# A change to a kernel

A Trainium2 kernel in raw Bass. Each change is traced through the code before it is run; then its result is given, and at the end why.

## The inputs

From the reference program:

~~~python
kernel_name = 'mk_adj_preln_d2_adj_512_eabbc8'
_drawn_inputs = setup_inputs
def setup_inputs(seed: int = 0):
    np.random.seed(seed)
    _w = jnp.asarray
    def _rec_inputs():
        import jax
        import jax.numpy as jnp
        _gk = jax.random.key(seed)
        x = -0.0005207 + 1.001 * jax.random.normal(jax.random.fold_in(_gk, 1), (3327, 512), jnp.float32)
        _a = jax.random.bernoulli(jax.random.fold_in(_gk, 2), 0.00240457, (3327, 3327))
        adj = _a.astype(jnp.int32)
        return x, adj
    x, adj = _rec_inputs()
    def _L0_gnn_setup():
        import jax, jax.numpy as jnp
        import numpy as np
        ALPHA = 0.2
        NEG_INF = -9000000000000000.0
        N, IN_F, H, OUT_F = (4096, 512, 4, 128)
        key = jax.random.key(seed)
        ks = jax.random.split(key, 6)
        x = jax.random.normal(ks[0], (N, IN_F), dtype=jnp.float32)
        adj = jax.random.randint(ks[1], (N, N), 0, 2, dtype=jnp.int32)
        M = jax.random.uniform(ks[2], (N, N), dtype=jnp.float32)
        W = jax.random.normal(ks[3], (IN_F, H * OUT_F), dtype=jnp.float32) * (1.414 * (2.0 / (IN_F + H * OUT_F)) ** 0.5)
        a_self = jax.random.normal(ks[4], (1, H, OUT_F), dtype=jnp.float32) * 0.1
        a_neighs = jax.random.normal(ks[5], (1, H, OUT_F), dtype=jnp.float32) * 0.1
        return {'x': x, 'adj': adj, 'M': M, 'W': W, 'a_self': a_self, 'a_neighs': a_neighs}
    _L0_gnn_all = _L0_gnn_setup()
    _L0_gnn_in = {k: v for k, v in _L0_gnn_all.items() if k in ('W', 'a_self', 'a_neighs', )}
    del _L0_gnn_all
    def _L1_gnn_setup():
        import jax, jax.numpy as jnp
        import numpy as np
        key = jax.random.key(seed)
        kX, kA, k1, k2, k3, k4 = jax.random.split(key, 6)
        N, Cin, Cout = (8192, 512, 512)
        X = jax.random.normal(kX, (N, Cin), dtype=jnp.float32)
        A = jax.random.randint(kA, (N, N), 0, 2, dtype=jnp.int32)
        bound = 1.0 / np.sqrt(Cin)
        W_nb = jax.random.uniform(k1, (Cout, Cin), jnp.float32, -bound, bound)
        b_nb = jax.random.uniform(k2, (Cout,), jnp.float32, -bound, bound)
        W_line = jax.random.uniform(k3, (Cout, Cin), jnp.float32, -bound, bound)
        b_line = jax.random.uniform(k4, (Cout,), jnp.float32, -bound, bound)
        return {'X': X, 'A': A, 'W_nb': W_nb, 'b_nb': b_nb, 'W_line': W_line, 'b_line': b_line, 'neibor_num': 64}
    _L1_gnn_all = _L1_gnn_setup()
    _L1_gnn_in = {k: v for k, v in _L1_gnn_all.items() if k in ('W_nb', 'b_nb', 'W_line', 'b_line', )}
    del _L1_gnn_all
    return {
        "x": x,
        "adj": adj,
        "L0_gnn_W": _L0_gnn_in["W"],
        "L0_gnn_a_self": _L0_gnn_in["a_self"],
        "L0_gnn_a_neighs": _L0_gnn_in["a_neighs"],
        "L1_gnn_W_nb": _L1_gnn_in["W_nb"],
        "L1_gnn_b_nb": _L1_gnn_in["b_nb"],
        "L1_gnn_W_line": _L1_gnn_in["W_line"],
        "L1_gnn_b_line": _L1_gnn_in["b_line"],
    }
def setup_inputs(seed=0):
    import zlib
    import numpy as np
    out = dict(_drawn_inputs(seed))
    spreads = {}
    factors = {'L1_gnn_b_nb': 4.181, 'L1_gnn_b_line': 3.827}
    for name, (base, spread) in spreads.items():
        noise = np.random.default_rng([zlib.crc32(name.encode()), seed]).standard_normal(out[name].shape)
        drawn = base * np.exp(spread * noise) if base else spread * noise
        out[name] = jnp.asarray(drawn.astype(out[name].dtype))
    for name, factor in factors.items():
        out[name] = (out[name] * factor).astype(out[name].dtype)
    return out
~~~

## The kernel

This version passes the check below. Parts that the changes do not touch are left out, as marked.

~~~python
from contextlib import ExitStack
import concourse.bass as bass
from concourse import mybir
F32 = mybir.dt.float32
F16 = mybir.dt.float16
BF16 = mybir.dt.bfloat16
I32 = mybir.dt.int32
U16 = mybir.dt.uint16
U8 = mybir.dt.uint8
ALU = mybir.AluOpType
ACT = mybir.ActivationFunctionType
AX_X = mybir.AxisListType.X
ds = bass.ds
def gnn_two_layers(nc, x, adj, W, a_self, a_neighs, W_nb, b_nb, W_line, b_line, out):
    N, C = x.shape
    P = 128
    Q = -(-N // (2 * P))
    NT = 2 * Q
    NP = NT * P
    LAST = N // 2 - (Q - 1) * P
    KT = C // P
    H, FH = a_self.shape[1], a_self.shape[2]
    FA = FH + 1
    CW = Q * P
# ... lines 25 to 30 left out
    XS = 2048.0
    WS = 256.0
    YS = 128.0
    U_TOP = 100.0
    HALVES = 16
    HB = [7, 6]
# ... lines 37 to 39 left out
    UNITS = 2 * NT
# ... lines 41 to 46 left out
    def node_rows(m, i, s, c0, c1, a=0, b=P):
        if isinstance(i, int):
            first = 2 * P * i + s + 2 * a
            return m[first:first + 2 * (b - a) - 1:2, c0:c1]
        rows = m[s:s + 2 * P * (Q - s) - 1:2, c0:c1].rearrange("(q m) c -> q m c", m=P)
        return rows[ds(i, 1)].rearrange("q m c -> (q m) c")
# ... lines 53 to 58 left out
    with ExitStack() as ctx:
        def sb(name, shape, dt):
            return ctx.enter_context(nc.sbuf_tensor(name, shape, dt))
        def sem(name):
            return ctx.enter_context(nc.semaphore(name))
        adjT = sb("adjT", [P, Q, NP, 2], U8)
        adjT16 = adjT[:, :, :, :].rearrange("p q n b -> p q (n b)").bitcast(U16)
        slots = sb("slots", [P, H + 1, NT, FA], F32)
        flat_slots = slots[:, :, :, :].rearrange("p s t f -> p s (t f)")
        work = sb("work", [P, 6 * CW], F32)
        aux = sb("aux", [P, 6 * C], F32)
        def view(region, at, *shape, dt=F32):
            per = {F32: 1, I32: 1, F16: 2, U8: 4, BF16: 2}[dt]
            n = 1
            for k in shape:
                n *= k
            v = region[:, at:at + -(-n // per)].bitcast(dt)[:, 0:n]
            names = "abcd"[:len(shape)]
            return v.rearrange(f"p ({' '.join(names)}) -> p {' '.join(names)}", **dict(zip(names, shape)))
# ... lines 78 to 83 left out
        W16 = view(work, 4 * CW, 2, KT, C, dt=F16)
        hsum = view(work, 4 * CW + KT * C, C)
        R = view(work, 0, 2, CW)
        q = view(work, 2 * CW, 2, CW)
# ... lines 88 to 104 stand in the diff
        y16 = slots[:, :, :, 0:FH].bitcast(F16).rearrange("p s t (a f) -> p s t a f", a=2)
        hmean = sb("hmean", [P, C], F32)
        wa = sb("wa", [P, KT, 2 * H], F32)
        wa16 = sb("wa16", [P, 2, KT, 2 * H], F16)
        ident = sb("ident", [P, P], F32)
# ... lines 110 to 119 left out
        nbias = sb("nbias", [P, 2], F32)
# ... lines 121 to 126 left out
        r_i = sb("r_i", [P, H, NT], F32)
        Kj = sb("Kj", [P, H, NT], F32)
        nKj = r_i
        flag = sb("flag", [P, 1], I32)
# ... lines 131 to 136 stand in the diff
        TPB = 3
        NB = -(-Q // TPB)
        BANKS = [[2, 3, 4, 0, 1], [5, 6, 7, 0, 1]]
        OWN = 3
        def acc(c, m):
            return ps[:, BANKS[c][m // TPB], (m % TPB) * FA:(m % TPB + 1) * FA]
        def tile_of(a, L):
            return a[:, 0:H, ds(L, 1), 0:FH].rearrange("p h a f -> p h (a f)")
        def by_head(v):
            return v.rearrange("p (h f) -> p h f", h=H)
        s_x = [sem(f"x_loaded{s}") for s in range(2)]
# ... lines 148 to 163 left out
        s_hsum = sem("hsum_added")
# ... lines 165 to 170 left out
        s_hi = sem("hT_high_done")
# ... lines 172 to 174 left out
        s_g = sem("adj_half_transposed")
# ... lines 176 to 185 left out
        s_R = [sem(f"R_loaded{c}") for c in range(2)]
# ... lines 187 to 195 left out
        s_q = sem("q_ready")
        s_p = sem("p_ready")
        s_pe = sem("p_consumed")
        s_den = sem("den_done")
        s_rden = sem("rden_done")
        s_ev = sem("bank_copied")
# ... lines 202 to 204 left out
        c_scan = sem("c1_scan_done")
        c_dif = sem("c1_difference_done")
        c_keep = sem("c1_keep_done")
# ... lines 208 to 214 stand in the diff
        s_wtc = [sem("wT_high_done"), sem("wT_low_done")]
        s_x2 = [sem(f"x_again_loaded{s}") for s in range(2)]
        s_xo = sem("x_added")
        s_x1 = sem("x1_done")
        s_z = sem("z_product_done")
        s_yz = sem("y_product_done")
        s_yhi = sem("y_high_done")
        s_ylo = sem("y_low_done")
        s_zt = sem("z_biased")
# ... lines 224 to 228 left out
        s_dt = sem("mean_biased")
        s_dl = sem("mean_leaky")
        s_do = sem("out_tile_done")
# ... lines 232 to 237 stand in the diff
            for i in range(peel):
                for s in range(2):
                    body(i, s, i == 0 and s == 0, False)
            with eng.Fori(peel, end) as i:
                for s in range(2):
                    body(i, s, False, False)
            for i in range(end, stop):
                for s in range(2):
                    body(i, s, False, i == Q - 1 and s == 1)
        def early(i):
            return isinstance(i, int) and i == 0
        def is_last(i, s):
            return isinstance(i, int) and i == Q - 1 and s == 1
        def loaded(i, s):
            return HALVES * (Q - 1 + NR) if is_last(i, s) else i * HALVES + HALVES
        block = ctx.enter_context(nc.Block())
        @block.sync
# ... lines 255 to 261 stand in the diff
                    sp.dma_start(adj_i[r0:r1, c0:c1], node_rows(adj, i, b, c0, c1, r0, r1)) \
                      .then_inc(s_adj[g], HALVES)
            def stage_a(i, s, first, last):
# ... lines 265 to 297 left out
            sp.wait_ge(s_hsum, NT)
            sp.dma_start(w_nb_raw, W_nb.rearrange("(k p) n -> p k n", p=P)).then_inc(s_wnb, HALVES)
            with sp.Fori(1, Q - 1) as i:
                for g in range(2):
# ... lines 302 to 316 stand in the diff
                def c1(i, b, first, last):
                    if not first:
                        sp.wait_ge(c_scan, i * 2 + b)
                    if last:
                        sp.wait_ge(c_pad, 1)
                    for r0, r1 in ROWS if last else [(0, P)]:
# ... lines 323 to 330 stand in the diff
                    load_x(i, s, s_x2)
            in_pairs(sp, reload)
            sp.wait_ge(s_zt, NT)
            sp.wait_ge(s_yz, NT)
            for s in range(2):
                sp.wait_ge(s_zs[s], HALVES * Q)
            sp.dma_start(bnb, b_nb.rearrange("(a n) -> a n", a=1).to_broadcast([P, C])).then_inc(s_bnb, HALVES)
# ... lines 338 to 352 left out
        def _(pool):
# ... lines 354 to 362 left out
            nc.gpsimd.tensor_copy(ident_b[:, :], ident[:, :]).then_inc(s_const, 1)
            nc.gpsimd.memset(slots[:, 1:H + 1, :, FH:FA], 1.0).then_inc(s_const, 1)
            nc.gpsimd.memset(hsum, 0.0).then_inc(s_hs0, 1)
            pool.wait_ge(s_hs0, 1)
            def sum_h(i, s, first, last):
# ... lines 368 to 374 stand in the diff
            pool.wait_ge(s_xpad, 1)
            sum_h(Q - 1, 0, False, False)
            sum_h(Q - 1, 1, False, True)
            pool.wait_ge(s_hsum, NT)
            nc.gpsimd.memset(adj8_b[:, N:NP], 0).then_inc(s_cpad, 1)
# ... lines 380 to 383 left out
            for g, (c0, c1) in enumerate(HC):
                pool.wait_ge(s_cast, UNITS - 3 + g)
                nc.gpsimd.memset(adj_i[P - 32:P, c0:c1], 0).then_inc(s_apad, 1)
                pool.wait_ge(s_apad, g + 1)
# ... lines 388 to 405 stand in the diff
                    pool.wait_ge(s_zs[s], i * HALVES)
                nc.gpsimd.tensor_tensor(by_head(zo[:, s, :]), by_head(zl[:, s, :]), tile_of(slots, i + s * Q),
                                        ALU.add).then_inc(s_zo, 1)
            def stage_c2(i, s, first, last):
                if has_nxt2(i) and not is_last(*nxt(i, s)) and not (isinstance(i, int) and i == Q - 2 and s == 1):
# ... lines 411 to 418 stand in the diff
        def _(act):
            def std_(i, s, base):
                act.wait_ge(s_mv, i * 2 + s + (base + 1))
                nc.scalar.activation(std[:, s:s + 1], cvar[:, s:s + 1], ACT.Sqrt, bias=eps[:, 0:1],
                                     scale=1.0 / C).then_inc(s_std, 1)
            def relu(i, s, base, src, semaphores):
                t = i * 2 + s
                act.wait_ge(s_coef, t + (base + 1))
# ... lines 427 to 433 stand in the diff
                c0, c1 = HC[g]
                if is_last(i, b):
                    act.wait_ge(s_adj[g], HALVES * (2 * Q - 1 + NR))
                else:
                    act.wait_ge(s_adj[g], i * HALVES + (b * Q + 1) * HALVES)
                if b or not early(i):
                    act.wait_ge(s_g, u - 1)
                nc.scalar.activation(dst[:, c0:c1], adj_i[:, c0:c1], ACT.Copy, scale=float(EDGE),
                                     accum_out=cnt2[:, ds(i + b * Q, 1), g]).then_inc(s_cast, 1)
            def hT_high(i, s, base):
                t = i * 2 + s
# ... lines 445 to 451 stand in the diff
            def stage_a(i, s, first, last):
                hT_high(i, s, 0)
# ... lines 454 to 473 left out
            nc.scalar.activation(hsum16[:, 0, :, :], ps[:, 1, :].rearrange("p (k n) -> p k n", k=KT), ACT.Copy,
                                 scale=XS / N).then_inc(s_hsh, 1)
# ... lines 476 to 482 left out
            def q_step(h, c, i, s, first=False):
                L = i + s * Q
                if not first:
                    act.wait_ge(s_p, h * (2 * NT) + i * 2 + (c * NT + s - 1))
                nc.scalar.activation(q[:, s, :], R[:, c, :], ACT.Relu,
                                     bias=nKj[:, ds(h, 1), ds(L, 1)].rearrange("p a b -> p (a b)"),
                                     scale=Fj[:, ds(h, 1), ds(L, 1)].rearrange("p a b -> p (a b)")).then_inc(s_q, 1)
# ... lines 490 to 497 left out
            for s in range(2):
                q_step(0, 0, Q - 1, s)
                cast(Q - 1, s, 1, adj8_b)
            act.wait_ge(s_R[1], HALVES)
# ... lines 502 to 548 stand in the diff
                nc.scalar.activation(keep16[:, s, :, :].rearrange("p (q b) i -> p q i b", b=2),
                                     adjT[:, :, ds((i + s * Q) * P, P), :], ACT.Copy, scale=1.0 / KEEP) \
                  .then_inc(s_k16, 1)
            in_pairs(act, to16)
        @block.vector
        def _(dve):
            def variance(i, s, base, src):
                t = i * 2 + s
                if base == 0:
                    dve.wait_ge(s_x[s], loaded(i, s))
                nc.vector.bn_stats(stats[:, s, :], src(i, s)).then_inc(s_bn, 1)
                dve.wait_ge(s_bn, t + (base + 1))
                if base or not early(i):
                    dve.wait_ge(s_hn, t + (base - 1))
                nc.vector.tensor_tensor(both[:, s, :], stats[:, s, 1:3], stats[:, s, 4:6], ALU.add)
                nc.vector.tensor_tensor(gap[:, s, 0:1], stats[:, s, 1:2], stats[:, s, 4:5], ALU.subtract) \
                  .then_inc(s_gap, 1)
                dve.wait_ge(s_gap, t + (base + 1))
                nc.vector.scalar_tensor_tensor(out=gap[:, s, 1:2], in0=gap[:, s, 0:1], scalar=C / 4,
                                               in1=gap[:, s, 0:1], op0=ALU.mult, op1=ALU.mult).then_inc(s_gap2, 1)
                dve.wait_ge(s_gap2, t + (base + 1))
                nc.vector.tensor_tensor(cvar[:, s:s + 1], both[:, s, 1:2], gap[:, s, 1:2], ALU.add).then_inc(s_mv, 1)
            def coefs(i, s, base):
                t = i * 2 + s
                dve.wait_ge(s_std, t + (base + 1))
                nc.vector.reciprocal(rstd[:, s:s + 1], std[:, s:s + 1]).then_inc(s_rstd, 1)
                dve.wait_ge(s_rstd, t + (base + 1))
                nc.vector.scalar_tensor_tensor(out=nbias[:, s:s + 1], in0=both[:, s, 0:1], scalar=-0.5,
                                               in1=rstd[:, s:s + 1], op0=ALU.mult, op1=ALU.mult).then_inc(s_coef, 1)
            def copy_half(i, g, b, offset, of, to):
                dve.wait_ge(of, i * 2 + (offset + g + 1))
                nc.vector.tensor_copy(adjT16[:, HS[g]:HS[g] + HB[g], ds((i + b * Q) * P, P)],
# ... lines 581 to 587 stand in the diff
                L = i + s * Q
                nc.vector.tensor_scalar(tile_of(slots[:, 1:H + 1], L), by_head(ps[:, 2 + s, :]), 1.0 / (XS * WS), None,
                                        ALU.mult)
                nc.vector.tensor_scalar(sn[:, :, ds(L, 1)].rearrange("p h a -> p (h a)"), ps[:, 4 + s, 0:2 * H],
                                        1.0 / (XS * WS), None, ALU.mult).then_inc(s_hev, 1)
# ... lines 593 to 645 left out
            def p_step(h, c, i, s, first=False):
                step = h * (2 * NT) + i * 2 + (c * NT + s)
                dve.wait_ge(s_q, step + 1)
                if not first:
                    dve.wait_ge(s_pe, step - 1)
                nc.vector.scalar_tensor_tensor(out=Pt[:, s, :], in0=q[:, s, :],
                                               scalar=Kj[:, ds(h, 1), ds(i + s * Q, 1)].rearrange("p a b -> p (a b)"),
                                               in1=adjT[:, ds(i, 1), c * CW:(c + 1) * CW, s].rearrange("p a n -> p (a n)"),
                                               op0=ALU.add, op1=ALU.mult).then_inc(s_p, 1)
# ... lines 655 to 669 left out
            def denominators(h, c):
# ... lines 671 to 679 left out
                for m0, m1 in ((FULL, FULL + TPB), (FULL + TPB, Q)):
                    bank = BANKS[c][m0 // TPB]
# ... lines 682 to 686 left out
                nc.vector.reciprocal(den[:, 0:Q], den[:, 0:Q]).then_inc(s_rden, 1)
                dve.wait_ge(s_rden, rnd + 1)
            def normalise(h, c, b):
                for m in range(b * TPB, min(b * TPB + TPB, Q)):
                    ins = nc.vector.tensor_scalar(
# ... lines 692 to 698 stand in the diff
                    for b in range(OWN, NB):
                        normalise(*before, b)
                p_step(h, c, 0, 1, first=with_adj)
                if with_adj:
                    copy_half(0, 0, 1, UNITS_A, s_g, s_gev)
                if before is not None:
                    normalise(*before, 0)
                for s in range(2):
                    p_step(h, c, 1, s)
                    if with_adj:
# ... lines 709 to 715 stand in the diff
                            copy_half(*prv(i, s), 1, UNITS_A, s_g, s_gev)
                if with_adj:
                    copy_half(Q - 1, 1, 1, UNITS_A, s_g, s_gev)
                    counts()
                    dve.wait_ge(s_gev, UNITS)
                    dve.wait_ge(s_cn, 6)
            dve.wait_ge(s_hmc, 1)
            dve.wait_ge(s_gev, UNITS_A)
            round_(0, 0, None, with_adj=True)
            round_(0, 1, (0, 0))
# ... lines 726 to 740 stand in the diff
                def c1(i, b, first, last):
                    t = i * 2 + b
                    dve.wait_ge(c_adjs, HALVES * (NT - 1 + NR) if last else i * (2 * HALVES) + (b + 1) * HALVES)
                    if not first:
# ... lines 745 to 748 left out
                    if not first:
                        dve.wait_ge(c_g, t * 2)
                    nc.vector.tensor_tensor(c_keep8[:, 0:N], count[:, 1:N + 1], count[:, 0:N],
                                            ALU.subtract).then_inc(c_dif, 1)
                    dve.wait_ge(c_dif, t + 1)
                    nc.vector.tensor_scalar(c_keep8[:, 0:N], c_keep8[:, 0:N], float(EDGE), None,
                                            ALU.mult).then_inc(c_keep, 1)
# ... lines 756 to 789 stand in the diff
                    dve.wait_ge(s_zo, i * 2 + s - 1)
                nc.vector.scalar_tensor_tensor(out=zl[:, s, :], in0=zt[:, s, :], scalar=SLOPE, in1=zt[:, s, :],
                                               op0=ALU.mult, op1=ALU.max).then_inc(s_zl, 1)
# ... lines 793 to 799 stand in the diff
                    coefs(i + 1, s, LN_A)
# ... lines 801 to 810 stand in the diff
                y_low(Q - 1, s)
            dve.wait_ge(s_bnb, HALVES)
            def stage_d(i, s, first, last):
                t = i * 2 + s
                L = i + s * Q
# ... lines 816 to 825 left out
                nc.vector.scalar_tensor_tensor(out=do[:, s, :], in0=dl[:, s, :], scalar=some[:, ds(L, 1)],
                                               in1=zin[:, s, :], op0=ALU.mult, op1=ALU.add).then_inc(s_do, 1)
            in_pairs(dve, stage_d)
        @block.tensor
        def _(pe):
            def transposes(i, s, base):
# ... lines 832 to 844 stand in the diff
                u = i * 2 + (g + b * UNITS_A)
                pe.wait_ge(s_cast, u + 1)
                if b or not early(i):
                    pe.wait_ge(s_gev, u - 1)
                half(g, src).then_inc(s_g, 1)
            def split_product(dst, x_hi, x_lo, w_hi, w_lo, k):
                nc.tensor.matmul(dst, x_hi, w_hi, start=(k == 0), stop=False)
                nc.tensor.matmul(dst, x_hi, w_lo, start=False, stop=False)
                return nc.tensor.matmul(dst, x_lo, w_hi, start=False, stop=(k == KT - 1))
            def product(i, s):
                t = i * 2 + s
                pe.wait_ge(s_lo, t + 1)
# ... lines 857 to 863 stand in the diff
            def stage_a(i, s, first, last):
                transposes(i, s, 0)
                if not first:
# ... lines 867 to 874 left out
            for k in range(KT):
                ins = nc.tensor.matmul(ps[:, 1, k * P:(k + 1) * P], hsum[:, k * P:(k + 1) * P], ones[:, :],
# ... lines 877 to 883 left out
            for k in range(KT):
                ins = split_product(ps[:, 2, :], hsum16[:, 0, k, :], hsum16[:, 1, k, :], W16[:, 0, k, :],
# ... lines 886 to 888 left out
            def step(h, c, i, s):
                fst, lst = early(i) and s == 0, is_last(i, s)
                pe.wait_ge(s_p, h * (2 * NT) + i * 2 + (c * NT + s + 1))
                for m in range(Q):
                    if fst and m == OWN * TPB and not (early(h) and c == 0):
                        pe.wait_ge(s_ev, h * (2 * NB) + ((c - 1) * NB + NB - OWN))
                    ins = nc.tensor.matmul(acc(c, m), Pt[:, s, m * P:(m + 1) * P],
# ... lines 896 to 916 stand in the diff
                def c1(i, b, first, last):
                    t = i * 2 + b
                    for g in range(2):
# ... lines 920 to 938 stand in the diff
                if not early(i):
                    pe.wait_ge(s_zt, t - 1)
                for w in (1, 0):
# ... lines 942 to 953 stand in the diff
            products(Q - 1, 1)
            pe.wait_ge(s_ylo, NT)
            def stage_d(i, s, first, last):
# ... lines 957 to 959 left out
                for j in range(NT):
                    for part in range(2):
                        ins = nc.tensor.matmul(ps[:, s, :], keep16[:, s, j, :], y16[:, 0:H, j // 2 + j % 2 * Q, part, :],
# ... lines 963 to 982 left out
~~~

## The check

Each version is built for the chip and then run in the instruction-level simulator with its race detector on. The run must end, and the outputs must be finite and agree with the reference within bounds. A version can fail by a data race, a semaphore race, a deadlock, NaN or inf, wrong values, a read of memory that it has not written, or a refusal by the build. The simulator fills memory that was never written with NaN and refuses most reads of bytes that still belong to an earlier tile.

## Change 1, to the kernel above

~~~diff
--- before.py
+++ after.py
@@ -88,17 +88,29 @@
         Pt = view(work, 4 * CW, 2, CW)
         adj8_b = view(aux, 0, NP, dt=U8)
         w_nb_raw = view(aux, 2 * C, KT, C)
-        c_adj = view(work, 0, NP, dt=I32)
-        c_keep8 = view(work, NP, NP, dt=U8)
-        count = view(flat_slots[:, H, :], KT * C, NP + 4, dt=U8)
-        w_line_raw = view(flat_slots[:, H, :], 0, KT, C)
-        wT16 = view(work, 0, 2, 2, KT, C, dt=F16)
-        at = 2 * KT * C
-        zt, zl, zo = (view(work, at + 2 * C * k, 2, C) for k in range(3))
-        bline = view(work, at + 6 * C, C)
+        w_line_raw = [view(aux, 0, KT, C // 2), view(work, 0, KT, C // 2)]
+        w_nb16 = view(aux, 2 * C, KT * KT, 2, P, dt=F16)
+        w_line16 = [view(aux, 0, KT * KT // 2, 2, P, dt=F16), view(work, 0, KT * KT // 2, 2, P, dt=F16)]
+        def w_raw(w, k, o):
+            if w == 0:
+                return w_nb_raw[:, o, k * P:(k + 1) * P]
+            return w_line_raw[k // 2][:, o, k % 2 * P:(k % 2 + 1) * P]
+        def w_part(w, part, k):
+            if w == 0:
+                return w_nb16[:, k:KT * KT:KT, part, :]
+            return w_line16[k // 2][:, k % 2:KT * KT // 2:2, part, :]
+        c_adj = view(work, 2 * CW, NP, dt=I32)
+        c_keep8 = view(work, 2 * CW + NP, NP, dt=U8)
+        count = view(flat_slots[:, H, :], 0, NP + 4, dt=U8)
+        x_c2 = [view(work, 2 * C, C), view(work, CW, C)]
+        bline = view(work, CW + C, C)
+        hn_c2 = view(work, 2 * CW, 2, C)
+        hT16_c2 = view(work, 2 * CW + 2 * C, 2, 2, C, dt=F16)
+        zt, zl, zo = (view(work, 4 * CW + 2 * C * k, 2, C) for k in range(3))
+        T_BANK, Y_BANK, Z_BANK = (2, 5), (3, 7), (4, 6)
         xb = view(aux, 0, 2, C)
-        hn = view(aux, 2 * C, 2, C)
-        hT16 = view(aux, 4 * C, 2, 2, C, dt=F16)
+        hn_a = view(aux, 2 * C, 2, C)
+        hT16_a = view(aux, 4 * C, 2, 2, C, dt=F16)
         keep16 = view(work, 0, 2, NT, P, dt=F16)
         zin, dt_, dl, do = (view(work, NP + 2 * C * k, 2, C) for k in range(4))
         bnb = view(work, NP + 8 * C, C)
@@ -131,6 +143,7 @@
         empty = sb("empty", [P, NT], F32)
         some = sb("some", [P, NT], F32)
         den = sb("den", [P, Q], F32)
+        spare = sb("spare", [P, 1], F32)
         ps = ctx.enter_context(nc.psum_tensor("ps", [P, 8, C], F32))
         psb = ps[:, :, :].bitcast(BF16)
         psw = ps[:, :, :].bitcast(U16)
@@ -208,7 +221,7 @@
         c_g = sem("c1_half_transposed")
         c_gev = sem("c1_half_copied")
         s_wnb = sem("w_nb_loaded")
-        s_wl = sem("w_line_loaded")
+        s_wl = [sem(f"w_line_half{k}_loaded") for k in range(2)]
         s_bl = sem("b_line_loaded")
         s_bnb = sem("b_nb_loaded")
         s_wt = sem("w_transposed")
@@ -232,6 +245,17 @@
         s_zin = [sem(f"z_loaded{s}") for s in range(2)]
         s_out = [sem(f"out_stored{s}") for s in range(2)]
         LN_A = NT
+        def ln_buffers(base, s):
+            if base == 0:
+                return hn_a[:, s, :], hT16_a[:, s, :, :], ps[:, s, :]
+            return hn_c2[:, s, :], hT16_c2[:, s, :, :], ps[:, T_BANK[s], :]
+        LATE = Q - 4
+        W_ROWS = [(0, k) for k in range(KT)] + [(1, k) for k in range(KT)]
+        def w_row_at(c, t):
+            g = t - 2 * LATE + (KT + 2) * c
+            return g if 0 <= t - 2 * LATE and g < (KT + 2 if c == 0 else 2 * KT) else None
+        def w_bank(g):
+            return 5 + g % 3 if g < KT + 2 else 2 + g - (KT + 2)
         STEPS = H * 2 * NT
         def in_pairs(eng, body, stop=Q, peel=1):
             end = stop - peel if stop == Q else stop
@@ -255,7 +279,8 @@
         def _(sp):
             def load_x(i, s, semaphore):
                 for a, b in ROWS if is_last(i, s) else [(0, P)]:
-                    sp.dma_start(xb[a:b, s, :], node_rows(x, i, s, 0, C, a, b)).then_inc(semaphore[s], HALVES)
+                    dst = xb[a:b, s, :] if semaphore is s_x else x_c2[s][a:b, :]
+                    sp.dma_start(dst, node_rows(x, i, s, 0, C, a, b)).then_inc(semaphore[s], HALVES)
             def load_adj(i, b, g):
                 c0, c1 = HC[g]
                 for r0, r1 in ROWS if is_last(i, b) else [(0, P)]:
@@ -302,15 +327,22 @@
                     stage_b_adj(i, g)
             for g in range(2):
                 stage_b_adj(Q - 1, g)
+            def load_w_line(half):
+                sp.dma_start(w_line_raw[half], W_line[:, half * (C // 2):(half + 1) * (C // 2)]
+                             .rearrange("(o p) n -> p o n", p=P)).then_inc(s_wl[half], HALVES)
+            sp.wait_ge(s_g, UNITS)
+            load_w_line(0)
             with sp.Fori(1, H) as h:
                 for c in range(2):
                     sp.wait_ge(s_q, (h * 2 + (c - 1)) * NT)
                     load_r(h, c)
-            sp.wait_ge(s_g, UNITS)
+            sp.wait_ge(s_q, (2 * H - 1) * NT)
+            load_w_line(1)
             load_x(0, 0, s_x2)
+            sp.wait_ge(s_q, 2 * H * NT)
             load_x(0, 1, s_x2)
-            sp.wait_ge(s_pe, STEPS)
-            sp.dma_start(w_line_raw, W_line.rearrange("(k p) n -> p k n", p=P)).then_inc(s_wl, HALVES)
+            sp.dma_start(bline, b_line.rearrange("(a n) -> a n", a=1).to_broadcast([P, C])).then_inc(s_bl, HALVES)
+            sp.wait_ge(s_p, STEPS)
             sp.wait_ge(s_flag, 1)
             many = sp.value_load(flag[0:1, 0:1], min_val=0, max_val=1)
             with sp.If(many > 0):
@@ -323,8 +355,6 @@
                         sp.dma_start(c_adj[r0:r1, 0:N], node_rows(adj, i, b, 0, N, r0, r1)).then_inc(c_adjs, HALVES)
                 in_pairs(sp, c1)
                 sp.wait_ge(c_gev, UNITS)
-            sp.wait_ge(s_ev, H * 2 * NB)
-            sp.dma_start(bline, b_line.rearrange("(a n) -> a n", a=1).to_broadcast([P, C])).then_inc(s_bl, HALVES)
             def reload(i, s, first, last):
                 if not early(i):
                     sp.wait_ge(s_xo, i * 2 + s - 1)
@@ -368,7 +398,7 @@
                 pool.wait_ge(s_hn, i * 2 + s + 1)
                 if not first:
                     pool.wait_ge(s_hsum, i * 2 + s)
-                nc.gpsimd.tensor_tensor(hsum, hsum, hn[:, s, :], ALU.add).then_inc(s_hsum, 1)
+                nc.gpsimd.tensor_tensor(hsum, hsum, hn_a[:, s, :], ALU.add).then_inc(s_hsum, 1)
             in_pairs(pool, sum_h, stop=Q - 1)
             pool.wait_ge(s_hsum, NT - 2)
             nc.gpsimd.memset(xb[P - 32:P, 1, :], 0.0).then_inc(s_xpad, 1)
@@ -388,18 +418,18 @@
             pool.wait_ge(s_ctop, 1)
             nc.gpsimd.partition_all_reduce(topa[:, H:H + 1], top[:, H:H + 1], P, bass.bass_isa.ReduceOp.max) \
               .then_inc(s_ctopa, 1)
-            pool.wait_ge(s_pe, STEPS)
-            pool.wait_ge(s_ev, H * 2 * NB)
+            def add_x(i, s):
+                pool.wait_ge(s_x2[s], loaded(i, s))
+                o = tile_of(slots, i + s * Q)
+                nc.gpsimd.tensor_tensor(o, by_head(x_c2[s]), o, ALU.add).then_inc(s_xo, 1)
+            pool.wait_ge(s_ev, (2 * H - 1) * NB)
+            add_x(0, 0)
             pool.wait_ge(s_flag, 1)
             many = pool.value_load(flag[0:1, 0:1], min_val=0, max_val=1)
             with pool.If(many > 0):
                 pool.wait_ge(c_scan, NT - 1)
                 nc.gpsimd.memset(c_adj[P - 32:P, :], 0).then_inc(c_pad, 1)
                 pool.wait_ge(c_gev, UNITS)
-            def add_x(i, s):
-                pool.wait_ge(s_x2[s], loaded(i, s))
-                o = tile_of(slots, i + s * Q)
-                nc.gpsimd.tensor_tensor(o, by_head(xb[:, s, :]), o, ALU.add).then_inc(s_xo, 1)
             def add_z(i, s):
                 pool.wait_ge(s_zl, i * 2 + s + 1)
                 if not early(i):
@@ -411,8 +441,10 @@
                     add_x(*nxt(i + 1, s))
                 if not first:
                     add_z(*prv(i, s))
-            for t in range(3):
-                add_x(t // 2, t % 2)
+            pool.wait_ge(s_ev, (2 * H - 1) * NB + 1)
+            add_x(0, 1)
+            add_x(1, 0)
+            pool.wait_ge(s_ev, 2 * H * NB)
             in_pairs(pool, stage_c2, peel=2)
             add_z(Q - 1, 1)
         @block.scalar
@@ -427,7 +459,7 @@
                 if not early(i):
                     for sm, v in semaphores:
                         act.wait_ge(sm, t + (v - 1))
-                nc.scalar.activation(by_head(hn[:, s, :]), src(i, s), ACT.Relu, bias=nbias[:, s:s + 1],
+                nc.scalar.activation(by_head(ln_buffers(base, s)[0]), src(i, s), ACT.Relu, bias=nbias[:, s:s + 1],
                                      scale=rstd[:, s:s + 1]).then_inc(s_hn, 1)
             def cast(i, g, b, dst):
                 u = i * 2 + g + b * UNITS_A
@@ -445,7 +477,8 @@
                 act.wait_ge(s_xT, t + (base + 1))
                 if not early(i):
                     act.wait_ge(s_mm if base == 0 else s_yz, t - 1)
-                nc.scalar.activation(hT16[:, s, 0, :], ps[:, s, :], ACT.Copy, scale=XS).then_inc(s_hi, 1)
+                _, hT16, bank = ln_buffers(base, s)
+                nc.scalar.activation(hT16[:, 0, :], bank, ACT.Copy, scale=XS).then_inc(s_hi, 1)
             def x_src(i, s):
                 return by_head(xb[:, s, :])
             a_used = [(s_xT, 0), (s_hsum, 0)]
@@ -502,47 +535,57 @@
             with act.Fori(0, Q) as i:
                 for s in range(2):
                     q_step(0, 1, i, s)
-            with act.Fori(1, H) as h:
+            with act.Fori(1, H - 1) as h:
                 for c in range(2):
                     act.wait_ge(s_R[c], h * HALVES + HALVES)
                     with act.Fori(0, Q) as i:
                         for s in range(2):
                             q_step(h, c, i, s)
-            act.wait_ge(s_pe, STEPS)
-            act.wait_ge(s_ev, H * 2 * NB)
+            for c in range(2):
+                act.wait_ge(s_R[c], H * HALVES)
+                with act.Fori(0, LATE) as i:
+                    for s in range(2):
+                        q_step(H - 1, c, i, s)
+                for t in range(2 * LATE, NT):
+                    q_step(H - 1, c, t // 2, t % 2)
+                    g = w_row_at(c, t - 2)
+                    if g is not None:
+                        act.wait_ge(s_wt, g + 1)
+                        nc.scalar.activation(w_part(W_ROWS[g][0], 0, W_ROWS[g][1]),
+                                             ps[:, w_bank(g), :].rearrange("p (o n) -> p o n", o=KT), ACT.Copy,
+                                             scale=WS).then_inc(s_wtc[0], 1)
+                    if c == 1 and t == NT - 2:
+                        std_(0, 0, LN_A)
             act.wait_ge(s_flag, 1)
             many = act.value_load(flag[0:1, 0:1], min_val=0, max_val=1)
             with act.If(many > 0):
                 act.wait_ge(c_gev, UNITS)
-            for k in range(KT):
-                for w in range(2):
-                    act.wait_ge(s_wt, 2 * k + w + 1)
-                    nc.scalar.activation(wT16[:, w, 0, k, :], ps[:, 2 * (k % 2) + w, :], ACT.Copy, scale=WS) \
-                      .then_inc(s_wtc[0], 1)
             def y_high(i, s):
                 act.wait_ge(s_yz, i * 2 + s + 1)
                 act.wait_ge(s_zo, i * 2 + s + 1)
                 act.dma_start(z_dram[ds((i + s * Q) * P, P), :], zo[:, s, :]).then_inc(s_zs[s], HALVES)
                 nc.scalar.activation(y16[:, 0:H, ds(i + s * Q, 1), 0, :].rearrange("p h a f -> p h (a f)"),
-                                     by_head(ps[:, 2 + s, :]), ACT.Copy, scale=YS / (XS * WS)).then_inc(s_yhi, 1)
+                                     by_head(ps[:, Y_BANK[s], :]), ACT.Copy, scale=YS / (XS * WS)).then_inc(s_yhi, 1)
             def x1_src(i, s):
                 return tile_of(slots, i + s * Q)
             def stage_c2(i, s, first, last):
-                hT_high(i, s, LN_A)
+                if not first:
+                    hT_high(i, s, LN_A)
                 if not early(i):
                     y_high(i - 1, s)
                 if has_nxt2(i):
                     std_(i + 1, s, LN_A)
                 if not last:
                     relu(*nxt(i, s), LN_A, x1_src, [(s_xT, LN_A)])
-            act.wait_ge(s_wt, 2 * KT)
-            std_(0, 0, LN_A)
+            act.wait_ge(s_p, STEPS)
             relu(0, 0, LN_A, x1_src, [(s_xT, LN_A)])
+            hT_high(0, 0, LN_A)
             std_(0, 1, LN_A)
             in_pairs(act, stage_c2, peel=2)
             for s in range(2):
                 y_high(Q - 1, s)
             act.wait_ge(s_yz, NT)
+            act.wait_ge(s_zt, NT)
             def to16(i, s, first, last):
                 if not early(i):
                     act.wait_ge(s_nb, i * 2 + s - 1)
@@ -581,7 +624,8 @@
                                       psw[:, 6 + g, 0:HB[g] * P].rearrange("p (j i) -> p j i", i=P)).then_inc(to, 1)
             def hT_low(i, s, base):
                 dve.wait_ge(s_hi, i * 2 + s + (base + 1))
-                nc.vector.scalar_tensor_tensor(out=hT16[:, s, 1, :], in0=ps[:, s, :], scalar=XS, in1=hT16[:, s, 0, :],
+                _, hT16, bank = ln_buffers(base, s)
+                nc.vector.scalar_tensor_tensor(out=hT16[:, 1, :], in0=bank, scalar=XS, in1=hT16[:, 0, :],
                                                op0=ALU.mult, op1=ALU.subtract).then_inc(s_lo, 1)
             def copy_h(i, s):
                 dve.wait_ge(s_mm, i * 2 + s + 1)
@@ -692,7 +736,30 @@
                         slots[:, ds(h, 1), c * Q + m, 0:FH].rearrange("p a f -> p (a f)"),
                         acc(c, m)[:, 0:FH], den[:, m:m + 1], None, ALU.mult)
                 ins.then_inc(s_ev, 1)
-            def round_(h, c, before, with_adj=False):
+            def w_low(g):
+                dve.wait_ge(s_wtc[0], g + 1)
+                w, k = W_ROWS[g]
+                nc.vector.scalar_tensor_tensor(out=w_part(w, 1, k),
+                                               in0=ps[:, w_bank(g), :].rearrange("p (o n) -> p o n", o=KT), scalar=WS,
+                                               in1=w_part(w, 0, k), op0=ALU.mult, op1=ALU.subtract) \
+                  .then_inc(s_wtc[1], 1)
+            def x1_variance(i, s):
+                dve.wait_ge(s_xo, i * 2 + s + 1)
+                o = tile_of(slots, i + s * Q)
+                nc.vector.scalar_tensor_tensor(out=o, in0=by_head(hmean[:, :]), scalar=empty[:, ds(i + s * Q, 1)], in1=o,
+                                               op0=ALU.mult, op1=ALU.add).then_inc(s_x1, 1)
+                dve.wait_ge(s_x1, i * 2 + s + 1)
+                nc.vector.memset(spare[:, :], 0.0)
+                variance(i, s, LN_A, lambda i, s: tile_of(slots, i + s * Q))
+            def last_head_round(c):
+                for t in range(2 * LATE, NT):
+                    p_step(H - 1, c, t // 2, t % 2)
+                    g = w_row_at(c, t - 1)
+                    if g is not None:
+                        w_low(g)
+                    if c == 1 and t == NT - 4:
+                        x1_variance(0, 0)
+            def round_(h, c, before, with_adj=False, until=Q):
                 p_step(h, c, 0, 0, first=with_adj)
                 if before is not None:
                     denominators(*before)
@@ -709,7 +776,7 @@
                         copy_half(*prv(1, s), 1, UNITS_A, s_g, s_gev)
                     if before is not None:
                         normalise(*before, 1 + s)
-                with dve.Fori(2, Q) as i:
+                with dve.Fori(2, until) as i:
                     for s in range(2):
                         p_step(h, c, i, s)
                         if with_adj:
@@ -726,15 +793,18 @@
             dve.wait_ge(s_ctopa, 1)
             nc.vector.tensor_scalar(flag[:, :], topa[:, H:H + 1], float(EDGE * NEIGH), None, ALU.is_gt) \
               .then_inc(s_flag, 1)
-            with dve.Fori(1, H) as h:
+            with dve.Fori(1, H - 1) as h:
                 round_(h, 0, (h - 1, 1))
                 round_(h, 1, (h, 0))
-            denominators(H - 1, 1)
-            for b in range(NB):
-                normalise(H - 1, 1, b)
+            round_(H - 1, 0, (H - 2, 1), until=LATE)
+            last_head_round(0)
+            round_(H - 1, 1, (H - 1, 0), until=LATE)
+            last_head_round(1)
+            coefs(0, 0, LN_A)
             dve.wait_ge(s_flag, 1)
             many = dve.value_load(flag[0:1, 0:1], min_val=0, max_val=1)
             with dve.If(many > 0):
+                dve.wait_ge(s_pe, STEPS)
                 nc.vector.memset(c_keep8[:, N:NP], 0).then_inc(c_zero, 1)
                 nc.vector.memset(count[:, 0:1], 0).then_inc(c_zero, 1)
                 dve.wait_ge(c_zero, 2)
@@ -756,34 +826,29 @@
                     for g in range(2):
                         dve.wait_ge(c_g, t * 2 + g + 1)
                         nc.vector.tensor_copy(adjT16[:, HS[g]:HS[g] + HB[g], ds((i + b * Q) * P, P)],
-                                              psw[:, 6 + g, 0:HB[g] * P].rearrange("p (j i) -> p j i", i=P)) \
+                                              psw[:, 2 + g, 0:HB[g] * P].rearrange("p (j i) -> p j i", i=P)) \
                           .then_inc(c_gev, 1)
                 in_pairs(dve, c1)
                 dve.wait_ge(c_gev, UNITS)
-            for k in range(KT):
-                for w in range(2):
-                    dve.wait_ge(s_wtc[0], 2 * k + w + 1)
-                    nc.vector.scalar_tensor_tensor(out=wT16[:, w, 1, k, :], in0=ps[:, 2 * (k % 2) + w, :], scalar=WS,
-                                                   in1=wT16[:, w, 0, k, :], op0=ALU.mult, op1=ALU.subtract) \
-                      .then_inc(s_wtc[1], 1)
-            def x1_variance(i, s):
-                dve.wait_ge(s_xo, i * 2 + s + 1)
-                o = tile_of(slots, i + s * Q)
-                nc.vector.scalar_tensor_tensor(out=o, in0=by_head(hmean[:, :]), scalar=empty[:, ds(i + s * Q, 1)], in1=o,
-                                               op0=ALU.mult, op1=ALU.add).then_inc(s_x1, 1)
-                dve.wait_ge(s_x1, i * 2 + s + 1)
-                nc.vector.memset(den[:, 0:1], 0.0)
-                variance(i, s, LN_A, lambda i, s: tile_of(slots, i + s * Q))
+            denominators(H - 1, 1)
+            normalise(H - 1, 1, 0)
+            hT_low(0, 0, LN_A)
+            normalise(H - 1, 1, 1)
+            normalise(H - 1, 1, 2)
+            x1_variance(0, 1)
+            for b in range(OWN, NB):
+                normalise(H - 1, 1, b)
+            coefs(0, 1, LN_A)
             def y_low(i, s):
                 dve.wait_ge(s_yhi, i * 2 + s + 1)
                 nc.vector.scalar_tensor_tensor(
                     out=y16[:, 0:H, ds(i + s * Q, 1), 1, :].rearrange("p h a f -> p h (a f)"),
-                    in0=by_head(ps[:, 2 + s, :]), scalar=YS / (XS * WS),
+                    in0=by_head(ps[:, Y_BANK[s], :]), scalar=YS / (XS * WS),
                     in1=y16[:, 0:H, ds(i + s * Q, 1), 0, :].rearrange("p h a f -> p h (a f)"),
                     op0=ALU.mult, op1=ALU.subtract).then_inc(s_ylo, 1)
             def leaky_z(i, s):
                 dve.wait_ge(s_z, i * 2 + s + 1)
-                nc.vector.scalar_tensor_tensor(out=zt[:, s, :], in0=ps[:, 4 + s, :], scalar=1.0 / (XS * WS), in1=bline,
+                nc.vector.scalar_tensor_tensor(out=zt[:, s, :], in0=ps[:, Z_BANK[s], :], scalar=1.0 / (XS * WS), in1=bline,
                                                op0=ALU.mult, op1=ALU.add).then_inc(s_zt, 1)
                 dve.wait_ge(s_zt, i * 2 + s + 1)
                 if not early(i):
@@ -793,7 +858,8 @@
             def stage_c2(i, s, first, last):
                 if has_nxt2(i):
                     x1_variance(i + 1, s)
-                hT_low(i, s, LN_A)
+                if not first:
+                    hT_low(i, s, LN_A)
                 if not early(i):
                     y_low(i - 1, s)
                 if has_nxt2(i):
@@ -801,10 +867,6 @@
                 if not first:
                     leaky_z(*prv(i, s))
             dve.wait_ge(s_bl, HALVES)
-            x1_variance(0, 0)
-            coefs(0, 0, LN_A)
-            x1_variance(0, 1)
-            coefs(0, 1, LN_A)
             in_pairs(dve, stage_c2, peel=2)
             leaky_z(Q - 1, 1)
             for s in range(2):
@@ -832,13 +894,14 @@
                 pe.wait_ge(s_hn, i * 2 + s + (base + 1))
                 if not early(i):
                     pe.wait_ge(s_lo, i * 2 + s + (base - 1))
+                hn, _, bank = ln_buffers(base, s)
                 for k in range(KT):
-                    ins = nc.tensor.transpose(ps[:, s, k * P:(k + 1) * P], hn[:, s, k * P:(k + 1) * P], ident[:, :])
+                    ins = nc.tensor.transpose(bank[:, k * P:(k + 1) * P], hn[:, k * P:(k + 1) * P], ident[:, :])
                 ins.then_inc(s_xT, 1)
-            def half(g, src):
+            def half(g, src, bank=6):
                 for k in range(HB[g]):
                     j = HS[g] + k
-                    ins = nc.tensor.transpose(psb[:, 6 + g, k * P:(k + 1) * P],
+                    ins = nc.tensor.transpose(psb[:, bank + g, k * P:(k + 1) * P],
                                               src[:, j * 2 * P:(j + 1) * 2 * P].bitcast(BF16), ident_b[:, :])
                 return ins
             def adj_half(i, g, b, src):
@@ -857,7 +920,7 @@
                 if not early(i):
                     pe.wait_ge(s_hev, t - 1)
                 for k in range(KT):
-                    x_hi, x_lo = (hT16[:, s, part, k * P:(k + 1) * P] for part in range(2))
+                    x_hi, x_lo = (hT16_a[:, s, part, k * P:(k + 1) * P] for part in range(2))
                     split_product(ps[:, 2 + s, :], x_hi, x_lo, W16[:, 0, k, :], W16[:, 1, k, :], k)
                     ins = split_product(ps[:, 4 + s, 0:2 * H], x_hi, x_lo, wa16[:, 0, k, :], wa16[:, 1, k, :], k)
                 ins.then_inc(s_mm, 1)
@@ -896,21 +959,45 @@
                                            slots[:, ds(h + 1, 1), ds(i + s * Q, 1), :].rearrange("p a b f -> p (a b f)"),
                                            start=(fst and m % TPB == 0), stop=lst, skip_group_check=True)
                 ins.then_inc(s_pe, 1)
-            def round_(h, c, with_adj=False):
+            def round_(h, c, with_adj=False, with_w=False):
                 if not early(h):
                     pe.wait_ge(s_ev, h * (2 * NB) + (c - 1) * NB)
                 def both_steps(i, s, first, last):
                     if with_adj:
                         adj_half(i, s, 1, adj8_b)
                     step(h, c, i, s)
-                in_pairs(pe, both_steps)
+                if not with_w:
+                    in_pairs(pe, both_steps)
+                    return
+                for s in range(2):
+                    step(h, c, 0, s)
+                with pe.Fori(1, LATE) as i:
+                    for s in range(2):
+                        step(h, c, i, s)
+                for t in range(2 * LATE, NT):
+                    g = w_row_at(c, t)
+                    if g is not None:
+                        w_row(g)
+                    step(h, c, t // 2, t % 2)
+            def w_row(g):
+                w, k = W_ROWS[g]
+                if g >= 3:
+                    pe.wait_ge(s_wtc[1], g - 2)
+                for o in range(KT):
+                    ins = nc.tensor.transpose(ps[:, w_bank(g), o * P:(o + 1) * P], w_raw(w, k, o), ident[:, :])
+                ins.then_inc(s_wt, 1)
             round_(0, 0, with_adj=True)
             pe.wait_ge(s_gev, UNITS)
             round_(0, 1)
-            with pe.Fori(1, H) as h:
+            with pe.Fori(1, H - 1) as h:
                 for c in range(2):
                     round_(h, c)
-            pe.wait_ge(s_ev, H * 2 * NB)
+            pe.wait_ge(s_wnb, HALVES)
+            pe.wait_ge(s_wl[0], HALVES)
+            round_(H - 1, 0, with_w=True)
+            pe.wait_ge(s_wtc[1], KT + 2)
+            pe.wait_ge(s_wl[1], HALVES)
+            round_(H - 1, 1, with_w=True)
             pe.wait_ge(s_flag, 1)
             many = pe.value_load(flag[0:1, 0:1], min_val=0, max_val=1)
             with pe.If(many > 0):
@@ -920,19 +1007,9 @@
                         if not first:
                             pe.wait_ge(c_gev, t * 2 + g - 1)
                         pe.wait_ge(c_keep, t + 1)
-                        half(g, c_keep8).then_inc(c_g, 1)
+                        half(g, c_keep8, bank=2).then_inc(c_g, 1)
                 in_pairs(pe, c1)
                 pe.wait_ge(c_gev, UNITS)
-            pe.wait_ge(s_wnb, HALVES)
-            pe.wait_ge(s_wl, HALVES)
-            for k in range(KT):
-                for w, raw in enumerate((w_nb_raw, w_line_raw)):
-                    if k >= 2:
-                        pe.wait_ge(s_wtc[1], 2 * (k - 2) + w + 1)
-                    for o in range(KT):
-                        ins = nc.tensor.transpose(ps[:, 2 * (k % 2) + w, o * P:(o + 1) * P],
-                                                  raw[:, o, k * P:(k + 1) * P], ident[:, :])
-                    ins.then_inc(s_wt, 1)
             def products(i, s):
                 t = i * 2 + s
                 pe.wait_ge(s_lo, t + (LN_A + 1))
@@ -942,12 +1019,17 @@
                     if w == 0 and not early(i):
                         pe.wait_ge(s_ylo, t - 1)
                     for k in range(KT):
-                        ins = split_product(ps[:, 2 + 2 * w + s, :], hT16[:, s, 0, k * P:(k + 1) * P],
-                                            hT16[:, s, 1, k * P:(k + 1) * P], wT16[:, w, 0, k, :], wT16[:, w, 1, k, :], k)
+                        ins = split_product(ps[:, (Z_BANK if w else Y_BANK)[s], :], hT16_c2[:, s, 0, k * P:(k + 1) * P],
+                                            hT16_c2[:, s, 1, k * P:(k + 1) * P], w_part(w, 0, k), w_part(w, 1, k), k)
                     ins.then_inc(s_z if w else s_yz, 1)
             def stage_c2(i, s, first, last):
+                if early(i) and s == 1:
+                    pe.wait_ge(s_ev, (2 * H - 1) * NB + 1)
                 transposes(i, s, LN_A)
-                if not first:
+                if early(i) and s == 1:
+                    products(0, 0)
+                    pe.wait_ge(s_ev, 2 * H * NB)
+                elif not first:
                     products(*prv(i, s))
             pe.wait_ge(s_wtc[1], 2 * KT)
             in_pairs(pe, stage_c2, peel=2)
~~~

### Trace

1. The hunks in order.
   - Views: `w_line_raw` becomes two halves (aux 0, work 0). `w_nb16` and `w_line16` are fp16 over the raw words. `x_c2`, `bline`, `hn_c2`, `hT16_c2` and `zt/zl/zo` move inside `work`. `T_BANK`, `Y_BANK` and `Z_BANK` are new.
   - `spare` is new, and `s_wl` becomes two semaphores. Helpers `ln_buffers`, `LATE`, `w_row_at` and `w_bank` are added.
   - SP: `load_x` picks its target; the W_line halves and `bline` load earlier.
   - Pool: `hn_a` in `sum_h`; `add_x` is staged on `s_ev`.
   - ACT: weight casts and `std_(0,0)` move into the last head; `hT_high(0,0)` is hoisted; `to16` gains a wait on `s_zt`.
   - DVE: `w_low`, `last_head_round`, and a tail that interleaves normalise with layer-2 norm.
   - PE: `w_row` in the last head, new banks, staged `s_ev` waits.

2. Constants: N=3327, Q=13, NT=26, CW=1664, C=512, KT=4, H=4, NB=5, LATE=9, STEPS=208. For c=0, t=18..23 gives g=0..5. For c=1, `g=t-12` is kept below 8, so t=18,19 gives 6,7. `w_bank` gives 5,6,7,5,6,7 and then 2,3.

3. Do the in-place weights line up? Raw nb block (o,k) starts at word o·512+k·128. `w_nb16` entry o·4+k holds 256 fp16, which is 128 words at the same place. The line halves give o·256+(k%2)·128 both ways. ACT writes a block only after `act.wait_ge(s_wt, g + 1)`, when PE has transposed all four blocks of that row. `w_low` writes part 1 of the same blocks later. No unread raw word is overwritten.

4. Who owns the load targets? aux 0..1024 held `adj8_b` (832 words), and `sp.wait_ge(s_g, UNITS)` covers its last transpose. work 0..1024 and `x_c2[0]` (1024..1536) lie in R[0] (0..1664), and `s_q` ≥ 182 ends the last read of R[0]. `x_c2[1]` (1664..2176) and `bline` (2176..2688) lie in R[1], and `s_q` ≥ 208 ends that one. All clear.

5. Are banks 5..7 free for `w_row(0)`? They held round (2,1). PE's direct `s_ev` wait reaches only 27 of 30 by then. DVE, however, issues normalise of blocks 0, 1 and 2 before p_step(4), and PE has waited on `s_p` for step 17. The Trainium skill's TensorE page calls ACT/DVE strict FIFO and its PSUM page has engine-attached increments fire at completion, so the later `s_p` covers those reads. The kernel itself lets one increment cover the earlier members of a `normalise` group. Reuse at g=3..5 waits `s_wtc[1]` ≥ g-2. The next acc in 5..7 waits `s_wtc[1]` ≥ 6. g=6,7 use banks 2,3, whose (3,0) sums are normalised before p_step 4 of round (3,1).

6. Can the weight interleave lock? In c=0, DVE does p_step(19) and then waits for cast 0. ACT casts after q_step(20), which needs p_step(18) done. The cast needs `w_row(0)`, placed before PE step 18. p_step(19) needs steps only to 17. At t=21, `w_row(3)` needs `w_low(0)`, which follows p_step(19). The last, g=5: PE at t=23, ACT after q 25, DVE after p 24; q 25 needs p 23. c=1 has the same shape for g=6,7. It drains.

7. Early x1: `add_x(0,0)` waits `s_ev` ≥ 35, meaning every (3,0) block is written, tile L=0 included. `add_x(0,1)` is L=13, block 0 of c=1, waits 36, and the final tail normalises block 0 first. `add_x(1,0)` is L=1, in c=0. The rest wait for 40. PE in head 3 reads slot 4 only, while `tile_of` touches slots 0..3. DVE waits `s_xo` ≥ 1 at t=22 and ACT waits `s_mv` after q 24; neither SP nor Pool needs anything later from DVE for those. `spare` replaces `den[:, 0:1]`, so live denominators are untouched.

8. Layer-2 scratch: `hn_c2` (3328..4352) and `hT16_c2` (4352..5376) lie in q, and ACT waits `s_p` ≥ 208 before the first relu. `zt` starts at 6656 in Pt; it is written after `s_z`, issued by PE after all its steps. Both fit: `zo` ends at 9728 of 9984.

9. Does the final tail lock? DVE: normalise block 0, then `hT_low(0,0)` waits `s_hi` 27. That needs ACT relu(0,0) (coefs were done earlier) and PE transposes into bank 2, gated on `s_wtc[1]` ≥ 8, already reached. PE then waits `s_ev` 36 before transposing (0,1) into bank 5, whose sums DVE has read. ACT's first stage calls `std_(1,0)`, needing `x1_variance(1,0)`; DVE reaches that after `coefs(0,1)`, fed by `std_(0,1)`, which ACT does before the stage. `add_x(1,0)` needs no later event. `hT_high(0,0)` and `hT_low(0,0)` are each skipped on `first`, so they are counted once.

10. Banks in layer 2: products(0,0) writes 4 and 3, free after round (3,0) and `s_wtc[1]` 8. products(0,1) writes 6 and 7 after `s_ev` 40. PE fills 5 only after `relu(0,1)`, which needs `coefs(0,1)`, and by then DVE has read 6, 7, 0 and 1 too. Later reuse keeps the `s_lo`, `s_ylo` and `s_zt` waits.

11. After layer 2: `keep16` (0..3328) covers `bline` and `w_line16[1]`. ACT waits `s_yz` 26 and the new `s_zt` 26, covering both. `bnb` (7424..7936) covers `zt[1]` and `zl[0]`; the z-store waits imply `s_zo`, hence those reads. The `zin` load lines are left out.

12. Operands: matmul takes `w_part` as [128,4,128], the same form stage D uses for `y16`; PSUM writes stay fp32 and Pool touches only SBUF. `spare` adds one word per partition. The branch on `many` is not taken: density 0.0024 gives about 8 neighbours a row against a `neibor_num` of 64.

13. Weighing: no place leads to a failure. The riskiest access is `w_row(0)` into bank 5 after round (2,1), closed by the `s_p` wait in `step` with DVE's order. The likely outcome is a clean run.

Verdict before the run: it passes the check (chance of passing: 83 in 100).

### Result

The version passed the check.

## Why change 1 passed

A near version deadlocked:

~~~text
DeadlockException: Deadlock detected!
simulate(): machine quiescent with 56 timeline(s) still parked — deadlock:
  core 0 I-1056: parked on SemWait { wait: SyncWait { sync_type: semaphore, id: 113, ant_name: Some("variance_done"), wait_mode: sem_ge_imm, wait_value: Some(28), wait_reg: None }, receive_overhead_ns: 8 }
  core 0 I-2553: parked on SemWait { wait: SyncWait { sync_type: semaphore, id: 126, ant_name: Some("hT_high_done"), wait_mode: sem_ge_imm, wait_value: Some(27), wait_reg: None }, receive_overhead_ns: 7 }
[cut]
~~~

From that version to this one:

~~~diff
--- before.py
+++ after.py
@@ -570,5 +570,6 @@
                 return tile_of(slots, i + s * Q)
             def stage_c2(i, s, first, last):
-                hT_high(i, s, LN_A)
+                if not first:
+                    hT_high(i, s, LN_A)
                 if not early(i):
                     y_high(i - 1, s)
@@ -579,4 +580,5 @@
             act.wait_ge(s_p, STEPS)
             relu(0, 0, LN_A, x1_src, [(s_xT, LN_A)])
+            hT_high(0, 0, LN_A)
             std_(0, 1, LN_A)
             in_pairs(act, stage_c2, peel=2)
~~~

The change is most easily broken in the hand-over into layer 2, where ACT and DVE each wait on the other.

On DVE, `hT_low(0, 0, LN_A)` stands ahead of `x1_variance(0, 1)`. It waits on `s_hi` for 0 + 26 + 1 = 27, which only ACT's `hT_high(0, 0, LN_A)` raises. On ACT, `std_(0, 1, LN_A)` waits on `s_mv` for 1 + 27 = 28, which only `x1_variance(0, 1)` raises.

In the near version ACT met `std_(0, 1, LN_A)` first, because in layer 2 `hT_high` ran only inside `stage_c2`. Each engine then waited for work queued behind the other's wait. The message fits: I-1056 is parked on `variance_done` at 28 and I-2553 on `hT_high_done` at 27. By these values they are ACT's `std_(0, 1, LN_A)` and DVE's `hT_low(0, 0, LN_A)`.

Here `hT_high(0, 0, LN_A)` precedes `std_(0, 1, LN_A)`. It needs only `relu(0, 0, ...)` and PE's transposes into bank 2, so 27 is reached, DVE goes on, and 28 follows. `if not first:` keeps the tile from being cast twice.

The rule, in-order ACT and DVE queues, is in the Trainium skill's TensorE page; the cycle is in the code.

On a chip. No chip run of this version is shown, and a pass in the simulator leaves that open.

The trace in hindsight. The forecast was right. Step 9 decided it, but only partly: it places `std_(0,1)` before the stage and counts `hT_high(0,0)` once. For `s_hi` 27 it names relu and the transposes, yet it does not test that `hT_high(0, 0, LN_A)` stands ahead of `std_(0, 1, LN_A)`, the one order on which the near version died.

One clause of step 12 is false as written: not all PSUM writes are fp32, since `half`, which the diff edits, transposes into `psb`, the BF16 view of `ps`. The verdict does not rest on that clause. 

Step 11 leaves the `zin` loads to left-out lines. Step 12 takes 64 for the branch limit from the inputs; the lines that set `NEIGH` and `top` are left out. The pass settles, for this input in the simulator, the bank doubts of steps 5 and 10 and the interleave of step 6. The branch on `many` is likely not exercised.

To carry over. When a change interleaves the tail of one phase with the first tiles of the next on two in-order engines, list both queues side by side and check that the two do not each wait for an increment queued behind the other's wait; counting the increments alone does not show it.
